# A change to a kernel

A Trainium2 kernel in Tile. Each change is traced through the code before it is run; then its result is given, and at the end why.

## The inputs

From the reference program:

~~~python
kernel_name = 'mk_gnn_resnorm_d1_gnn_r8_a28e6c'
def setup_inputs(seed: int=0):
    np.random.seed(seed)
    _w = jnp.asarray
    def _rec_inputs():
        import jax
        import jax.numpy as jnp
        _gk = jax.random.key(seed)
        x = -0.0005121 + 1.001 * jax.random.normal(jax.random.fold_in(_gk, 1), (6250, 64), jnp.float32)
        src = jax.random.randint(jax.random.fold_in(_gk, 2), (200000,), 0, 6250, jnp.int32)
        dst = jax.random.randint(jax.random.fold_in(_gk, 3), (200000,), 0, 6250, jnp.int32)
        _o = jnp.argsort(dst, stable=True)
        src = src[_o]
        dst = dst[_o]
        edge_attr_32 = 0.000196303 + 1.00016 * jax.random.normal(jax.random.fold_in(_gk, 11), (200000, 32), jnp.float32)
        edge_attr_9 = 1.05584e-05 + 1.00008 * jax.random.normal(jax.random.fold_in(_gk, 12), (200000, 9), jnp.float32)
        node_vec = 0.00452826 + 1.00397 * jax.random.normal(jax.random.fold_in(_gk, 14), (6250,), jnp.float32)
        return (x, src, dst, edge_attr_32, edge_attr_9, node_vec)
    x, src, dst, edge_attr_32, edge_attr_9, node_vec = _rec_inputs()
    def _L0_gnn_setup():
        import jax, jax.numpy as jnp
        import numpy as np
        N = 6250
        E = 100000
        F = 64
        M = 9
        D = 32
        H = 64
        AVG_DEG = E / N
        key = jax.random.key(seed)
        ks = jax.random.split(key, 14)
        features = jax.random.normal(ks[0], (N, F), jnp.float32)
        edge_index = jax.random.randint(ks[1], (2, E), 0, N)
        edge_attr = jax.random.normal(ks[2], (E, D), jnp.float32)
        edge_sh = jax.random.normal(ks[3], (E, M), jnp.float32)
        c_noise = jax.random.normal(ks[4], (N,), jnp.float32)
        W1 = jax.random.normal(ks[5], (D, H), jnp.float32) / np.sqrt(D)
        b1 = jnp.zeros((H,), jnp.float32)
        W2 = jax.random.normal(ks[6], (H, M), jnp.float32) / np.sqrt(H)
        b2 = jnp.zeros((M,), jnp.float32)
        W_tp = jax.random.normal(ks[7], (F, M, F), jnp.float32) / np.sqrt(F * M)
        Wn1 = jax.random.normal(ks[8], (1, H), jnp.float32)
        bn1 = jnp.zeros((H,), jnp.float32)
        Wn2 = jax.random.normal(ks[9], (H, 2 * F), jnp.float32) / np.sqrt(H)
        bn2 = jnp.zeros((2 * F,), jnp.float32)
        return dict(features=features, edge_index=edge_index, edge_attr=edge_attr, edge_sh=edge_sh, c_noise=c_noise, W1=W1, b1=b1, W2=W2, b2=b2, W_tp=W_tp, Wn1=Wn1, bn1=bn1, Wn2=Wn2, bn2=bn2)
    _L0_gnn_all = _L0_gnn_setup()
    _L0_gnn_in = {k: v for k, v in _L0_gnn_all.items() if k in ('W1', 'b1', 'W2', 'b2', 'W_tp', 'Wn1', 'bn1', 'Wn2', 'bn2')}
    del _L0_gnn_all
    return {'x': x, 'src': src, 'dst': dst, 'edge_attr_32': edge_attr_32, 'edge_attr_9': edge_attr_9, 'node_vec': node_vec, 'L0_gnn_W1': _L0_gnn_in['W1'], 'L0_gnn_b1': _L0_gnn_in['b1'], 'L0_gnn_W2': _L0_gnn_in['W2'], 'L0_gnn_b2': _L0_gnn_in['b2'], 'L0_gnn_W_tp': _L0_gnn_in['W_tp'], 'L0_gnn_Wn1': _L0_gnn_in['Wn1'], 'L0_gnn_bn1': _L0_gnn_in['bn1'], 'L0_gnn_Wn2': _L0_gnn_in['Wn2'], 'L0_gnn_bn2': _L0_gnn_in['bn2']}
~~~

## The kernel

This version passes the check below. Parts that the changes do not touch are left out, as marked.

~~~python
from contextlib import ExitStack
import concourse.bass as bass
import concourse.tile as tile
from concourse import mybir
from concourse._compat import with_exitstack
F32 = mybir.dt.float32
I32 = mybir.dt.int32
U8 = mybir.dt.uint8
F16 = mybir.dt.float16
F32R = mybir.dt.float32r
AF = mybir.ActivationFunctionType
ALU = mybir.AluOpType
AX = mybir.AxisListType
P = 128
N, F, M, D, H, E = 6250, 64, 9, 32, 64, 200000
NJ = 49
NPAD = P * NJ
NT = (E + P - 1) // P
KB = 16
NBLK = (NT + KB - 1) // KB
W = 7
KW = KB * W
ZT = 8
FB = 2
AHEAD = 5
LEAD = 2
LB = 2
Q = 5
J = 7
SPS = 4
SPG = range(7, NBLK, SPS)
SPR = P // SPS
EPS = 1e-5
KH = 8
NROW = NPAD + P
NACC = 4
def rows(ap, n):
    return bass.AP(tensor=ap.tensor, offset=ap.offset, ap=[[0, n]] + [list(s) for s in ap.ap])
def pair(q):
    return [g for g in (2 * q - 1, 2 * q) if 0 <= g < NBLK]
def picked(g):
    return Q - 2 if g in (0, NBLK - 1) else Q - (g % 40 != 30)
def tiles(g):
    return min(KB, NT - g * KB)
def even(pool, p, n, dt, **kw):
    per = 32
    return pool.tile([p, -(-n // per) * per], dt, **kw)[:, 0:n]
@with_exitstack
def gnn_resnorm_kernel(ctx: ExitStack, tc: tile.TileContext, x, src, dst, dst_row, ea, sh, cn,
                       w1, b1, w2, b2, wtp, wn1, bn1, wn2, bn2, out):
    nc = tc.nc
    consts = ctx.enter_context(tc.tile_pool(name="consts", bufs=1))
    dram = ctx.enter_context(tc.tile_pool(name="dram", bufs=1, space=bass.MemoryType.DRAM))
    src_i = consts.tile([P, NBLK * KB], I32)
    dst_i = consts.tile([P, NBLK * KB], I32)
    w1bd = consts.tile([P, 2 * H], F32)
# ... lines 57 to 59 left out
    wtc2 = consts.tile([P, 5, F], F32)
    flag_i = even(consts, 1, 1, I32, name="flag_i")
    gam = consts.tile([P, NJ, F], F32)
    xb = consts.tile([P, NJ, F], F32)
    eps = even(consts, P, 1, F32, name="eps")
    with ExitStack() as fast:
        loads = fast.enter_context(tc.tile_pool(name="loads", bufs=3))
        work = fast.enter_context(tc.tile_pool(name="work", bufs=2))
        gath = fast.enter_context(tc.tile_pool(name="gath", bufs=AHEAD + 1))
        keep = fast.enter_context(tc.tile_pool(name="keep", bufs=1))
        psum = fast.enter_context(tc.tile_pool(name="psum", bufs=1, space=bass.MemoryType.PSUM))
        late = fast.enter_context(tc.tile_pool(name="late", bufs=2))
        pzw = [psum.tile([P, 4 * P], F32, tag=f"pz{i}", name=f"pzw{i}") for i in range(2)]
        pxw = [psum.tile([P, 4 * P], F32, tag=f"px{i}", name=f"pxw{i}") for i in range(3)]
        px_at, px_read, px_n = [0], [0], [2]
        def px_next():
            px_at[0] = (px_at[0] + 1) % px_n[0]
            return pxw[px_at[0]]
        def nk_p():
            return pxw[px_read[0]][:, 4 * P - 8:4 * P - 8 + J]
        def wi_p():
            return pxw[px_read[0]][:, 4 * P - 16:4 * P - 16 + W]
        hs, hs_dma = {}, {}
        due, read_by = {}, {}
        def room(g):
            hs[g] = gath.tile([P, KB, F], F32, tag="hs", name=f"hs{g}")
            hs_dma[g] = []
            due[g] = list(range(g * KB + (g in SPG), g * KB + tiles(g) - picked(g)))
        def gather(g, left=1, after=None):
            if g >= NBLK:
                return
            for k in range(-(-len(due[g]) // left)):
                t = due[g].pop(0)
                d = nc.gpsimd.indirect_dma_start(
                    out=hs[g][:, t - g * KB, :], out_offset=None, in_=x,
                    in_offset=bass.IndirectOffsetOnAxis(ap=src_i[:, t:t + 1], axis=0))
                if k == 0 and after is not None:
                    tc.add_manual_dep(d.ins, after.ins.name, mybir.DependencyInfo(
                        mybir.DependencyClass.Sync, mybir.DependencyReason.DATA), reason="its turn")
                hs_dma[g].append(d)
        row_a = keep.tile([len(SPG), P], I32)
        x8 = x.bitcast(U8).rearrange("n c -> (n c)")
        def load_rows(g, e0):
            _, vs = nc.values_load_multi_w_load_instructions(
                row_a[SPG.index(g):SPG.index(g) + 1, e0:e0 + SPR], engines=[mybir.EngineType.SP],
                min_val=0, max_val=4 * F * (NPAD - 1),
                skip_runtime_bounds_check_because="src is below N, as for the gathers")
            for k in range(SPR):
                nc.sync.dma_start(hs[g][e0 + k:e0 + k + 1, 0, :].bitcast(U8), x8[bass.ds(vs[k], 4 * F)].unsqueeze(0))
        pace = {}
        def beats(g, units):
            if g < NBLK:
                pace.update(g=g, done=0.0, every=units / max(1, len(due[g])))
                pace["next"] = pace["every"] / 2
        def beat(units, mm):
            if not pace:
                return
            pace["done"] += units
            while due[pace["g"]] and pace["done"] >= pace["next"]:
                gather(pace["g"], len(due[pace["g"]]), mm)
                pace["next"] += pace["every"]
        def beats_end():
            g = pace.pop("g", None)
            if g is not None and due[g]:
                gather(g)
            pace.clear()
        ident = keep.tile([P, P], F32)
        ident2 = keep.tile([P, F], F32)
        w2p = keep.tile([P, D], F32)
        b2c = even(keep, P, 1, F32, name="b2c")
        xs_w = keep.tile([P, 2 * NJ * F + 64], F32R)
# ... lines 131 to 133 left out
        nf = keep.tile([P, 2 * P], F32)
# ... lines 135 to 137 left out
        ztw = keep.tile([P, 4 * 5 * KB * 8], F32)
# ... lines 139 to 145 left out
        C = NBLK * Q
        jl = even(keep, P, C, F32, name="jl")
        kd = dram.tile([C, P], F16, name="kd")
        cn_d = dram.tile([P, NJ], F32, name="cn_d")
# ... lines 150 to 152 left out
        wn2a = keep.tile([H + 1, 2 * F], F32)
        ht = [keep.tile([H + 1, 4, P], F32, name=f"ht{k}") for k in range(2)]
# ... lines 155 to 159 left out
            def take():
                nc.vector.tensor_copy(s_f[:, 0:(g2 - g0) * Q].rearrange("p (g k) -> p g k", k=Q),
                                      src_i.rearrange("p (g k) -> p g k", k=KB)[:, g0:g2, KB - Q:])
                if g1 == NBLK:
                    nc.vector.tensor_copy(s_f[:, (g2 - g0) * Q:], src_i[:, NT - Q:NT])
# ... lines 165 to 176 left out
        def keys_turn(g0, kf, kt, p_kt=None):
            c0 = g0 * Q
            if p_kt is None:
                p_kt = psum.tile([P, 2, 4 * P], F32, tag="p1", name=f"p_kt{g0}")[:, 0, 0:P]
            nc.tensor.transpose(p_kt[0:KC * Q], kf, ident)
            nc.scalar.copy(kt[0:KC * Q], p_kt[0:KC * Q])
            return lambda: nc.sync.dma_start(kd[c0:c0 + KC * Q, :], kt[0:KC * Q])
        def relative(k0, k1):
            nc.vector.tensor_sub(rel[:, k0:k1], dst_i[:, k0:k1], row_r[:, k0:k1])
            if k1 == NBLK * KB:
                nc.vector.memset(rel[:, NT:], 0.0)
                if E % P:
                    nc.vector.memset(rel[E % P:, NT - 1:NT], 0.0)
        row_r = gam.rearrange("p j f -> p (j f)")[:, NBLK * KB:2 * NBLK * KB].bitcast(I32)
        KC = (NBLK - LB) // -(-(NBLK - LB) * Q // P)
        KN = 10 * KB
        def setup(temp):
# ... lines 194 to 212 left out
            first_i = temp.tile([NBLK, KB], I32)
            cn_j = temp.tile([NJ, P], F32)
            def loads_behind(x_read):
                d = nc.sync.dma_start(src_i[:, AHEAD * KB:], src[:, AHEAD * KB:])
                tc.add_manual_dep(d.ins, x_read.ins.name, mybir.DependencyInfo(
# ... lines 218 to 231 left out
            lo_i = temp.tile([P, NBLK], I32)
            nc.gpsimd.iota(lo_i, pattern=[[P, NBLK // 2], [P, 2]], base=-P, channel_multiplier=0)
            n_i = temp.tile([P, 2 * P], I32)
            nc.gpsimd.iota(n_i, pattern=[[1, 2 * P]], base=0, channel_multiplier=0)
            sel_i = temp.tile([P, P], I32)
            nc.gpsimd.iota(sel_i, pattern=[[1, P]], base=0, channel_multiplier=-W)
            p_i = temp.tile([P, 1], I32)
            nc.gpsimd.iota(p_i, pattern=[[1, 1]], base=0, channel_multiplier=1)
            nk_i = temp.tile([P, J], I32)
# ... lines 241 to 245 left out
            pf = temp.tile([P, 1], F32)
# ... lines 247 to 251 left out
            ones = temp.tile([P, P], F32)
            nc.vector.memset(ones, 1.0)
            sel_a = temp.tile([P, P], F32)
            nc.vector.tensor_scalar(sel_a[0:KB], sel_i[0:KB], -0.5, None, op0=ALU.is_gt)
            sel = temp.tile([P, P], F32)
            nc.vector.scalar_tensor_tensor(sel[0:KB], sel_i[0:KB], W - 0.5, sel_a[0:KB],
                                           op0=ALU.is_lt, op1=ALU.mult)
            one = temp.tile([1, 1], F32)
            nc.vector.memset(one, 0.0)
            def keys_first(g, kf, pk, act=False):
                pk_t[g] = pk
                spread = []
                for t in range(picked(g)):
# ... lines 265 to 267 left out
                    if act:
                        nc.scalar.mul(dg, ident, kf[:, c:c + 1])
                    else:
                        nc.vector.tensor_scalar(dg, ident, kf[:, c:c + 1], None, op0=ALU.mult)
                    spread.append(lambda t=t, dg=dg: nc.tensor.matmul(pk_t[g][:, t, :], ones, dg,
# ... lines 273 to 275 left out
            def high(h):
                return nc.scalar.copy(xs[0][:, h], xh[h])
            def low(h):
                nc.vector.tensor_sub(xs[1][:, h], xh[h], xs[0][:, h].bitcast(F32))
# ... lines 280 to 282 left out
            pk_0 = psum.tile([P, 2, 2 * P], F32, tag="s", name="pk_0").rearrange("p s e -> p (s e)")
# ... lines 284 to 300 left out
            def numbers(k):
                nc.scalar.copy(pxw[k][:, 4 * P - 8:4 * P - 8 + J], nk)
                nc.scalar.copy(pxw[k][:, 4 * P - 16:4 * P - 16 + W], wi)
            pick(0, 0, [spread[0:2], [lambda: hidden(0)], spread[2:4]])
            gather(1, 3, read_by[0, 0])
            first_t = temp.tile([NBLK, KB], F32)
            nc.scalar.copy(first_t, first_i)
            pw_i = temp.tile([P, 1], I32)
            nc.vector.tensor_scalar(pw_i, pf, 147.0, None, op0=ALU.mult)
            nc.vector.tensor_scalar(pw_i, pw_i, 10, None, op0=ALU.logical_shift_right)
            pw = temp.tile([P, 1], F32)
# ... lines 312 to 314 left out
            row_f = temp.tile([P, len(SPG)], F32)
            nc.vector.tensor_scalar(row_f, src_i[:, SPG[0] * KB:NBLK * KB:SPS * KB], 4.0 * F, None, op0=ALU.mult)
            pick(0, 1)
            gather(1, 2, read_by[0, 1])
            p_row = pzw[0][0:len(SPG), 0:P]
# ... lines 320 to 326 left out
            cn_s = temp.tile([P, NJ], F32)
            nc.scalar.copy(cn_s, p_cn)
            nc.sync.dma_start(cn_d, cn_s)
            second(0)
            numbers(0)
            hots(1, 0, 1)
            kb = [ztw[:, k * P:k * P + KC * Q] for k in range(6)]
            for f in keys_of(LB, LB + KC, kb):
                f()
            pick(0, 2)
            gather(1, 1, read_by[0, 2])
            numbers(1)
# ... lines 339 to 342 left out
            kt = temp.tile([P, P], F16)
            def keys_out():
                keys_turn(LB, kb[0], kt, pzw[1][:, 0:P])()
            pick(1, 0, [[lambda: None] * 3 + [keys_out]])
            gather(2, 4, read_by[1, 0])
            load_keys(LB)
# ... lines 349 to 355 left out
            nc.sync.dma_start(b2r, rows(b2, P))
            for f in weights(0):
                f()
            nc.vector.memset(wtc2[F:P, 4], 0.0)
            zero = temp.tile([P, 1], F32)
# ... lines 361 to 363 left out
            hots(1, 2, 3)
            pick(1, 1)
            gather(2, 3, read_by[1, 1])
            second(1)
            windows(0)
            hots(1, 3, Q)
            numbers(2)
            pick(1, 2)
            gather(2, 2, read_by[1, 2])
            px_n[0] = 3
# ... lines 374 to 376 left out
            hots(2, 0, 1)
            for f in weights(1):
                f()
            hots(2, 1, 2)
            pick(1, 3)
            gather(2, 1, read_by[1, 3])
            relative(2 * KB, KN)
# ... lines 384 to 389 left out
        def reach(k):
            if k < 2:
                nc.vector.tensor_reduce(ext[:, k:k + 1], rel, AX.X, (ALU.max, ALU.min)[k])
                return
            at = late.tile([KB, NBLK], F32, tag="at", name="at", bufs=1)
            nc.vector.tensor_sub(at, first_f, lo[0:KB])
            nc.vector.memset(bad, 0.0)
            for i, op in enumerate((ALU.max, ALU.min)):
                nc.vector.tensor_reduce(ext[0:KB, 2 + i:3 + i], at, AX.X, op)
            for i, (n, lim, op) in enumerate(((P, W - 0.5, ALU.is_gt), (P, -0.5, ALU.is_lt),
                                              (KB, 2 * P - W + 0.5, ALU.is_gt), (KB, -0.5, ALU.is_lt))):
                nc.vector.tensor_scalar(bad[0:n, i:i + 1], ext[0:n, i:i + 1], lim, None, op0=op)
        def reach_all(p_bad):
            nc.tensor.matmul(p_bad, nf[:, 1:2], bad, start=True, stop=True)
            n_bad = late.tile([1, 1], F32, tag="nb", name="n_bad", bufs=1)
            def count():
                nc.vector.tensor_reduce(n_bad, p_bad, AX.X, ALU.add)
                nc.vector.tensor_copy(flag_i, n_bad)
            return count
        cb = {}
        def gate_load(j0):
            nj = min(4, NJ - j0)
            cb[j0] = loads.tile([H, 4, P], F32, tag="cb", name=f"cb{j0}", bufs=2)
            nc.sync.dma_start(cb[j0][:, :nj].rearrange("h j p -> h (j p)"), rows(cn_v[j0 * P:(j0 + nj) * P], H))
        def gate_hidden(j0):
            nj = min(4, NJ - j0)
            nc.scalar.activation(ht[j0 // 4 % 2][0:H, :nj], cb.pop(j0)[:, :nj], AF.Silu, bias=bn1c, scale=wn1c)
        def gate(j, pe):
            nc.vector.tensor_scalar(gam[:, j, :], pe[:, 0:F], 1.0, 0.25, op0=ALU.add, op1=ALU.mult)
            nc.vector.tensor_add(xb[:, j, :], xb[:, j, :], pe[:, F:2 * F])
# ... lines 420 to 422 left out
        def finish(j0, j1, sums):
            y = late.tile([P, j1 - j0, F], F32, tag="y", name=f"y{j0}")
            middle, end = finish_nodes(nc, late, eps, sums, y, gam[:, j0:j1, :], xb[:, j0:j1, :], j0)
            def store():
                o = end()
                stores.append(lambda: nc.sync.dma_start(out_v[:, j0:j1, :], o))
            ends.extend([middle, store])
        def finish_block(j, sums):
            y = late.tile([P, 1, F], F32, tag="y", name=f"y{j}")[:, 0]
            st = late.tile([P, 6], F32, tag="sq", name=f"st{j}")
            mv = late.tile([P, 2], F32, tag="mean", name=f"mv{j}")
            var = late.tile([P, 1], F32, tag="var", name=f"var{j}")
            def first():
                nc.vector.tensor_mul(y, sums, gam[:, j])
                nc.vector.tensor_add(y, y, xb[:, j])
            def spread():
                nc.vector.bn_stats(st, y)
                nc.vector.bn_aggr(mv, st)
                nc.scalar.activation(var, mv[:, 1:2], AF.Sqrt, bias=eps)
            def end():
                nc.vector.reciprocal(var, var)
                o = late.tile([P, 1, F], F32, tag="o", name=f"o{j}")
                nc.vector.tensor_scalar(o[:, 0], y, mv[:, 0:1], var, op0=ALU.subtract, op1=ALU.mult)
                nc.sync.dma_start(out_v[:, j:j + 1, :], o)
            return first, spread, end
        ea_t, sh_t, oh_t, kr_t, st, a, zs = {}, {}, {}, {}, {}, {}, {}
        def load(g):
            n = min(LB, NBLK - g)
            e = loads.tile([P, LB, KB * P // 4], F32, tag="ea", name=f"ea{g}")
            s = loads.tile([P, LB, KB, M], F32, tag="sh", name=f"sh{g}")
# ... lines 453 to 455 left out
            def part(a0, a1):
                nc.sync.dma_start(e[:, a0:a1, :], ea[g + a0:g + a1].rearrange("g p c -> p g c"))
            def rest():
                nc.sync.dma_start(s[:, :n].rearrange("p g k m -> p g (k m)"), sh[g:g + n].rearrange("g p c -> p g c"))
# ... lines 460 to 464 left out
        def near(g):
            n = min(LB, NBLK - g)
            o = loads.tile([P, LB * KB, W], F32, tag="oh", name=f"oh{g}")
            nc.vector.tensor_tensor(
                o[:, :n * KB, :], rel[:, g * KB:(g + n) * KB].unsqueeze(2).to_broadcast([P, n * KB, W]),
                (wi_p() if g > 2 else wi)[:, None, :].to_broadcast([P, n * KB, W]), op=ALU.is_equal)
            for i in range(n):
                oh_t[g + i] = o[:, i * KB:(i + 1) * KB, :]
        def load_keys(g):
            n = min(LB, NBLK - g)
            kr = loads.tile([P, LB, Q, P], F16, tag="kr", name=f"kr{g}", bufs=2)
            nc.sync.dma_start(kr[:, 0:n].rearrange("p g t e -> p (g t e)"),
                              rows(kd[g * Q:(g + n) * Q, :].rearrange("c e -> (c e)"), P))
            for i in range(n):
                kr_t[g + i] = kr[:, i, Q - picked(g + i):, :]
        p1_t = {}
        def hidden(g, act=True, beside=None):
            e = ea_t.pop(g)
            p1 = psum.tile([P, 2, 4 * P], F32, tag="p1", name=f"p1_{g}")
            p1_t[g] = p1
            if beside:
                beside(p1[:, :, 2 * P:])
            half = [p1[:, 0, 0:2 * P], p1[:, 1, 0:2 * P], pzw[0][:, 2 * P:], pzw[1][:, 2 * P:]]
            for s in range(2):
                for q in range(4):
                    mm = nc.tensor.matmul(half[q][s * H:(s + 1) * H].rearrange("p (c t e) -> p c t e", c=4, t=2),
                                     w1bd[q * D:(q + 1) * D, (q % 2) * H:(q % 2 + 1) * H],
                                     e[q * D:(q + 1) * D].rearrange("p (s t c e) -> p s c t e", s=2, t=2, c=4)[:, s],
                                     start=True, stop=True)
            beat(4.5, mm)
            st[g] = work.tile([P, 4, 2 * P], F32, tag="st", name=f"st{g}")
            if act:
                hidden_act(g)
        def hidden_act(g, parts=(0, 1, 2)):
            if 0 in parts:
                nc.scalar.activation(st[g][:, 0:2], p1_t.pop(g)[:, :, 0:2 * P], AF.Silu, bias=b1c)
            for q in range(2):
                if q + 1 not in parts:
                    continue
                nc.scalar.activation(st[g][:, 2 + q], pzw[q][:, 2 * P:], AF.Silu, bias=b1c)
        p2, p2s = {}, {}
        def second(g):
            s = st.pop(g)
            p2[g] = psum.tile([P, 2, 2 * P], F32, tag="s", name=f"p2_{g}")
            for c in range(KB // 4):
                mm = nc.tensor.matmul(p2[g][c * D:(c + 1) * D, 0, :].rearrange("p (q e) -> p q e", q=4), w2p,
                                 s[:, :, c * 2 * D:(c + 1) * 2 * D], start=True, stop=True)
            beat(3.4, mm)
            p2s[g] = work.tile([P, 2 * P], F32, tag="p2s", name=f"p2s{g}")
            nc.scalar.activation(p2s[g], p2[g][:, 0, :], AF.Identity, bias=b2c)
        def weights(g):
            p, v = p2.pop(g), p2s.pop(g)
            def part():
                nc.vector.transpose(p[:, 1, :], v)
                sw = p[:, 0, 0:KB * M].rearrange("p (t m) -> p t m", m=M)
                sh = sh_t.pop(g)
                for i in range(2):
                    nc.vector.tensor_mul(
                        sw.rearrange("p (q s t) m -> p q s t m", s=2, t=2)[:, :, i],
                        p[:, 1, :].rearrange("p (q t d) -> p q t d", q=4, t=2)[:, :, :, i * M:(i + 1) * M],
                        sh.rearrange("p (q s t) m -> p q s t m", s=2, t=2)[:, :, i])
                a[g] = work.tile([P, KB, M, W], F32, tag="a", name=f"a{g}")
                nc.vector.tensor_mul(a[g], oh_t.pop(g)[:, :, None, :].to_broadcast([P, KB, M, W]),
                                     sw.unsqueeze(3).to_broadcast([P, KB, M, W]))
            return [part]
        hot_k = {}
        pk_t = {}
        def hots(g, t0, t1):
            n_p = nk if g in pk_t else nk_p()
            for t in range(t0, min(t1, picked(g))):
                hot_k[g, t] = late.tile([P, J, P], F32R, tag="hot_k", name=f"hot_k{g}_{t}", bufs=7)
                keys = pk_t[g] if g in pk_t else kr_t[g]
                nc.vector.tensor_tensor(hot_k[g, t], keys[:, t, None, :].to_broadcast([P, J, P]),
                                        n_p.unsqueeze(2).to_broadcast([P, J, P]), op=ALU.is_equal)
        def pick(g, t, other=()):
            other = [f for fs in other for f in fs]
            q = picked(g) if g < NBLK else 0
            if t >= q:
                for f in other:
                    f()
                return
            px = px_next()[:, 0:F * J].rearrange("p (f l) -> p f l", l=J)
            for h in range(J):
                for i in range(2):
                    mm = nc.tensor.matmul(px.rearrange("p f l -> p (f l)"), hot_k[g, t][:, h, :],
                                     xs[i][:, h].rearrange("p f l -> p (f l)"),
                                     start=(h == 0 and i == 0), stop=(h == J - 1 and i == 1))
                    if i == 1 and other:
                        other.pop(0)()
                    beat(1, mm)
            for f in other:
                f()
            xm = late.tile([P, F, J], F32, tag="xm", name=f"xm{g}_{t}")
            c = (g + 1) * Q - q + t
            nc.vector.scalar_tensor_tensor(xm, li[:, None, :].to_broadcast([P, F, J]), jl[:, c:c + 1], px,
                                           op0=ALU.is_equal, op1=ALU.mult)
            px_read[0] = px_at[0]
            read_by[g, t] = nc.vector.tensor_reduce(hs[g][:, tiles(g) - q + t, :], xm, AX.X, ALU.add)
        def sums(g):
            z = zs[g] = zt[:, g % 4]
            if tiles(g) < KB:
                nc.vector.memset(z[:, :, tiles(g):, :], 0.0)
            return z
        def windows(g, k0s=None, last=None):
            nk = tiles(g)
            end = g == NBLK - 1
            hsg, ag = hs[g], a[g]
            z = zs[g] if g in zs else sums(g)
            for k0 in range(0, nk, ZT) if k0s is None else k0s:
                n = min(ZT, nk - k0)
                k1 = 0
                if last is not None:
                    n, k1 = (n, n - 1) if last else (n - 1, 0)
                pz = [pzw[k0 // ZT][:, 0:ZT // 2 * M * W].rearrange("p (k m w) -> p k m w", m=M, w=W)] * 2
                if end and last is not False:
                    pe = px_next()[:, 0:ZT // 2 * M * W].rearrange("p (k m w) -> p k m w", m=M, w=W)
                    pz = [pe if last else pz[0], pe]
                for k in range(k1, n):
                    v = k % 2
                    mm = nc.tensor.matmul(pz[v][v * F:(v + 1) * F, k // 2].rearrange("p m w -> p (m w)"),
                                          hsg[:, k0 + k, :], ag[:, k0 + k].rearrange("p m w -> p (m w)"),
                                          start=True, stop=True)
                    if k % 4 == 3:
                        beat(3.3, mm)
                    if k0 + k == 0:
                        for d in hs_dma.pop(g)[(g not in SPG):]:
                            tc.add_manual_dep(mm.ins, d.ins.name, mybir.DependencyInfo(
                                mybir.DependencyClass.Sync, mybir.DependencyReason.DATA), reason="rows of the group")
                for v in range(2):
                    for h in range(2):
                        k = k1 + (v - k1) % 2
                        if k >= n:
                            continue
                        copy = nc.vector.tensor_copy if last is False else nc.scalar.copy
                        copy(
                            z[h * F:(h + 1) * F, 0:5 - h, k0 + k:k0 + n:2, :].rearrange("p m k w -> p k m w"),
                            pz[v][v * F:(v + 1) * F, k // 2:(n + 1 - v) // 2, h:M:2, :])
        r, hot, carry, yt = {}, {}, {}, {}
        def halves(q, pr):
            n = len(pair(q))
            r[q] = work.tile([KW, 2, 2, F], F32R, tag="r", name=f"r{q}")
            nc.scalar.copy(r[q][:, 0:n, 0], pr)
            nc.vector.tensor_sub(r[q][:, 0:n, 1], pr, r[q][:, 0:n, 0].bitcast(F32))
            marks(q)
        def marks(q):
            for g in pair(q):
                if g in hot:
                    continue
                hot[g] = work.tile([KW, 2 * P], F32R, tag="c", name=f"c{g}")
                nc.vector.tensor_scalar(hot[g], nf[0:KW], nid[0:KW, g:g + 1], None, op0=ALU.is_equal)
        def project(q, pt=None):
            gs = pair(q)
            z = [zs.pop(g).rearrange("p c k w -> p c (k w)") for g in gs]
            if len(gs) == 1:
                pr = pt[0:KW, 0:F]
                for c in range(5):
                    nc.tensor.matmul(pr, z[0][:, c], wtc2[:, c, :], start=(c == 0), stop=(c == 4))
                return lambda: halves(q, pr.unsqueeze(1)), None
            if pt is None:
                pt = psum.tile([P, 2, 4 * P], F32, tag="p1", name=f"pt{q}")[:, 0, 0:KW]
            for c in range(5):
                for h in range(2):
                    mm = nc.tensor.matmul(pt[h * F:(h + 1) * F], wtc2[:, c, :], z[h][:, c], start=(c == 0), stop=(c == 4))
            beat(12, mm)
            rt = work.tile([P, KW], F32, tag="rt", name=f"rt{q}")
            def turn(rp):
                nc.tensor.transpose(rp, rt, ident)
                return lambda: halves(q, rp.rearrange("p (g f) -> p g f", g=2))
            return lambda: nc.scalar.copy(rt, pt), turn
        def place(q, pd):
            gs = pair(q)
            def part(k):
                nc.tensor.matmul(pd, r[q][:, k].rearrange("p s f -> p (s f)"), hot.pop(gs[k]),
                                 start=(k == 0), stop=(k == len(gs) - 1))
                if k == len(gs) - 1:
                    r.pop(q)
                    if q < NJ:
                        carry[q] = work.tile([P, P], F32, tag="carry", name=f"carry{q}")
                        nc.scalar.copy(carry[q], pd[:, P:2 * P])
                    if q > 0:
                        yt[q - 1] = work.tile([P, P], F32, tag="yt", name=f"yt{q}", bufs=3)
                        nc.vector.tensor_add(yt[q - 1], pd[:, 0:P], carry.pop(q - 1))
            return [lambda k=k: part(k) for k in range(len(gs))]
        def bring(j0, j1, py):
            return [lambda j=j: nc.tensor.matmul(py[:, j - j0], yt.pop(j), ident2, start=True, stop=True)
                    for j in range(j0, j1)]
        ps_t = {}
        turns = {}
        def nodes(i):
            if i == NBLK - 2:
                return place(i // 2 - 1, ps_t.pop(i)[:, 0])
            if i % 2 == 0 or i < 3:
                return []
            return place((i - 3) // 2, psum.tile([P, 2, 2 * P], F32, tag="s", name=f"ps{i}")[:, 0])
        def middle(i):
            j = i - 2
            q = (i - 6) // 2
            soon, reads, late_pu = [], [], []
            def beside(pu):
                if 0 <= j < NJ:
                    nc.tensor.matmul(pu[:, 0, 0:P], ht[j // 4 % 2][:, j % 4], wn2a, start=True, stop=True)
                    soon.append(lambda: gate(j, pu[:, 0, 0:P]))
                if i == 60:
                    reads.append(reach_all(pu[0:1, 1, P:P + 4]))
                if i % 2 == 1:
                    late_pu.append(pu[:, 0, P:P + KW])
                elif i - 1 in turns:
                    turn = turns.pop(i - 1)
                    if turn:
                        reads.append(turn(pu[0:KW, 0, P:2 * P]))
                if i % 2 == 0 and q >= 0 and q % FB == FB - 1:
                    py = pu[:, 1, 0:P].rearrange("p (j f) -> p j f", f=F)
                    for f in bring(q + 1 - FB, q + 1, py):
                        f()
                    reads.append(lambda: finish(q + 1 - FB, q + 1, py))
            hidden(i + 2, act=False, beside=beside)
            second(i + 1)
            hidden_act(i + 2)
            for f in soon:
                f()
            def projected():
                for pu in late_pu:
                    read, turns[i] = project(i // 2, pu)
                    read()
            return reads, projected
        def late_turn(i, q):
            ps_t[i] = psum.tile([P, 2, 2 * P], F32, tag="s", name=f"ps{i}")
            read = turns.pop(i - 1)(ps_t[i][0:KW, 1, 0:P])
            py = ps_t[i][:, 1, P:].rearrange("p (j f) -> p j f", f=F)
            for f in bring(q - 1, q + 1, py):
                f()
            read()
            finish(q - 1, q + 1, py)
        with tc.manual_schedule(), tc.tile_pool(name="temp", bufs=1) as temp:
            kb, kt = setup(temp)
            more_of = {2: keys_of(LB + KC, LB + 2 * KC, kb), 4: keys_of(LB + 2 * KC, LB + 3 * KC, kb),
                       8: keys_of(LB + 3 * KC, NBLK, kb),
                       6: [lambda k=k: relative(KN + k, min(KN + k + 352, NBLK * KB))
                           for k in range(0, NBLK * KB - KN, 352)]}
            tables = []
            for i in range(1, NBLK):
                if i + AHEAD < NBLK:
                    room(i + AHEAD)
                if i % LB == 0 and i + LB < NBLK:
                    near(i + LB)
                if i % LB == 1 and i + 1 + LB < NBLK:
                    load(i + 1 + LB)
                    load_keys(i + 1 + LB)
                if i % 4 == 3 and i + 1 < NJ:
                    gate_load(i + 1)
                for g in SPG:
                    if AHEAD - SPS < g - i <= AHEAD:
                        load_rows(g, (AHEAD - g + i) * SPR)
                while tables:
                    tables.pop()()
                while stores:
                    stores.pop(0)()
                beats(i + LEAD, 2 * J * picked(i + 1) + (21 if i % 2 == 0 else 33))
                more = []
                if i + 2 < NBLK:
                    more = [lambda: hots(i + 2, 0, 2)]
                pick(i + 1, 0, [nodes(i), more])
                if i + 2 < NBLK:
                    hots(i + 2, 2, 3)
                if 56 <= i <= 58:
                    reach(i - 56)
                if i == NBLK - 2:
                    break
                reads, projected = middle(i)
                if i % 4 == 1 and i - 1 < NJ:
                    gate_hidden(i - 1)
                pick(i + 1, 1, [weights(i + 1)])
                windows(i)
                for f in reads:
                    f()
                beside = more_of.pop(i, [])
                n = -(-len(beside) // (Q - 1))
                for t in range(2, Q + 1):
                    for f in beside[(t - 2) * n:(t - 1) * n]:
                        f()
                    if i + 2 < NBLK and t < Q:
                        hots(i + 2, t + 1, t + 2)
                    if t < Q:
                        pick(i + 1, t)
                    if t == 2:
                        projected()
                    if t == 2 and i == NBLK - 3:
                        late_turn(i + 1, NBLK // 2 - 4)
                    if t in (2, 3) and ends:
                        ends.pop(0)()
                beats_end()
                if i in (3, 5, 9):
                    tables.append(keys_turn(LB + KC * min((i - 1) // 2, 3), kb[0], kt))
            g = NBLK - 1
            q = NJ - 1
            second(g)
            nc.scalar.activation(root, eps, AF.Sqrt)
            windows(g - 1)
            pick(g, 1, [weights(g)])
            py = psum.tile([P, 1, F], F32, tag="s", name="py_l")
            for f in bring(q - 2, q - 1, py):
                f()
            finish(q - 2, q - 1, py)
            ends.pop(0)()
            sums(g)
            pt = psum.tile([P, 2, 4 * P], F32, tag="p1", name=f"pt{q}")
            read, turn = project(q, pt[:, 0, 0:KW])
            read()
            pick(g, 2, [[lambda: None] * 5 + [lambda: turn(pt[0:KW, 1, 0:P])()], ends])
            while stores:
                stores.pop(0)()
            py = psum.tile([P, 2, F], F32, tag="s", name="py")
            py = [py[:, b] for b in range(2)]
            def direct(b):
                if b == 0:
                    nc.tensor.matmul(py[0], carry.pop(q - 1), ident2, start=True, stop=False)
                for k, h in enumerate(pair(q)):
                    for s in range(2):
                        nc.tensor.matmul(py[b], hot[h][:, b * P:(b + 1) * P], r[q][:, k, s],
                                         start=(b == 1 and k == 0 and s == 0), stop=(b == 0 and k == 1 and s == 1))
            pick(g, 3)
            windows(g, [0])
            windows(g, [ZT], last=False)
            direct(0)
            windows(g, [ZT], last=True)
            direct(1)
            marks(NJ)
            bad_n = nc.values_load(flag_i[0:1, 0:1], min_val=0, max_val=4 * P,
                                   skip_runtime_bounds_check_because="a count of at most 4 P")
            z = zs.pop(g).rearrange("p c k w -> p c (k w)")
            pr = psum.tile([P, 2, 4 * P], F32, tag="p1", name="pr_n")
            for c in range(5):
                for k0, k1 in ((0, F), (F, KW)):
                    nc.tensor.matmul(pr[k0:k1, 0, 0:F], z[:, c, k0:k1], wtc2[:, c, :], start=(c == 0), stop=(c == 4))
            blocks = [finish_block(q - 1 + b, py[b]) for b in range(2)]
            blocks[0][0]()
            last = work.tile([KW, F], F32, tag="rt", name="last")
            nc.vector.tensor_copy(last, pr[0:KW, 0, 0:F])
            nc.tensor.matmul(py[1], hot[g][:, 0:P].bitcast(F32), last, start=False, stop=True)
            blocks[0][1]()
            blocks[1][0]()
            blocks[1][1]()
            for b in range(2):
                blocks[b][2]()
    with tc.If(bad_n > 0, label="general"):
        general_path(tc, dram, x, dst_row, ea, sh, src_i, dst_i, w1bd, b1c, w2bd, b2r, wtc2,
                     gam, xb, eps, out)
def finish_nodes(nc, work, eps, sums, y, gam, xb, tag):
    n = y.shape[1]
    nc.vector.tensor_mul(y, sums, gam)
    var = work.tile([P, n], F32, tag="var", name=f"var{tag}")
    def middle():
        nc.vector.tensor_add(y, y, xb)
        mean = work.tile([P, n], F32, tag="mean", name=f"mean{tag}")
        nc.vector.tensor_reduce(mean, y, AX.X, ALU.add)
        nc.vector.tensor_scalar(mean, mean, 1.0 / F, None, op0=ALU.mult)
        nc.vector.tensor_sub(y, y, mean.unsqueeze(2).to_broadcast([P, n, F]))
        sq = work.tile([P, n, F], F32, tag="sq", name=f"sq{tag}")
        nc.vector.tensor_mul(sq, y, y)
        nc.vector.tensor_reduce(var, sq, AX.X, ALU.add)
        nc.scalar.activation(var, var, AF.Sqrt, bias=eps, scale=1.0 / F)
    def end():
        nc.vector.reciprocal(var, var)
        o = work.tile([P, n, F], F32, tag="o", name=f"o{tag}")
        nc.vector.tensor_mul(o, y, var.unsqueeze(2).to_broadcast([P, n, F]))
        return o
    return middle, end
def general_path(tc, dram, x, dst_row, ea, sh, src_i, dst_i, w1bd, b1c, w2bd, b2r, wtc,
                 gam, xb, eps, out):
    nc = tc.nc
    with ExitStack() as ctx:
        loads = ctx.enter_context(tc.tile_pool(name="g_loads", bufs=2))
        work = ctx.enter_context(tc.tile_pool(name="g_work", bufs=1))
        keep = ctx.enter_context(tc.tile_pool(name="g_keep", bufs=1))
        psum = ctx.enter_context(tc.tile_pool(name="g_psum", bufs=1, space=bass.MemoryType.PSUM))
        jp = keep.tile([P, P], I32)
        nc.gpsimd.iota(jp, pattern=[[1, P]], base=0, channel_multiplier=-1)
        before = keep.tile([P, P], F32)
        nc.vector.tensor_scalar(before, jp, 0.0, None, op0=ALU.is_lt)
        spare_i = keep.tile([P, 1], I32)
        nc.gpsimd.iota(spare_i, pattern=[[1, 1]], base=NPAD, channel_multiplier=1)
        spare = keep.tile([P, 1], F32)
        nc.vector.tensor_copy(spare, spare_i)
        dst_f = keep.tile([P, NBLK * KB], F32)
        nc.vector.tensor_copy(dst_f, dst_i)
        to_spare = keep.tile([P, NBLK * KB], F32)
        nc.vector.tensor_scalar(to_spare, dst_f, -1.0, spare, op0=ALU.mult, op1=ALU.add)
        zero = work.tile([P, NROW * F // P], F32, tag="outer", name="zero")
        nc.vector.memset(zero, 0.0)
        acc = []
        for r in range(NACC):
            a = dram.tile([NROW, F], F32, name=f"acc{r}")
            nc.gpsimd.dma_start(a.rearrange("(p j) f -> p (j f)", p=P), zero)
            acc.append(a)
        for b in range(NBLK):
            c0 = b * KB
            nk = min(KB, NT - c0)
            ea_t = loads.tile([P, KB * P // 4], F32, tag="ea", name=f"g_ea{b}")
            nc.gpsimd.dma_start(ea_t, ea[b])
            sh_t = loads.tile([P, KB, M], F32, tag="sh", name=f"g_sh{b}")
            nc.gpsimd.dma_start(sh_t, sh[b].rearrange("p (k m) -> p k m", m=M))
            db = loads.tile([P, KB, P], I32, tag="db", name=f"g_db{b}", bufs=1)
            nc.gpsimd.dma_start(db.rearrange("p k e -> p (k e)"), rows(dst_row[b], P))
            st = []
            for i in range(2):
                p1 = psum.tile([P, KB * P // 4], F32, tag="mlp1", name=f"g_p1_{b}_{i}")
                nc.tensor.matmul(p1, w1bd[i * 64:(i + 1) * 64, :], ea_t[i * 64:(i + 1) * 64, :],
                                 start=True, stop=True)
                s = work.tile([P, KB * P // 4], F32, tag=f"st{i}", name=f"g_st{b}_{i}")
                nc.scalar.activation(s, p1, AF.Silu, bias=b1c)
                st.append(s)
            p2 = psum.tile([P, KB, M], F32, tag="mlp2", name=f"g_p2_{b}")
            for i in range(2):
                for c in range(KB // 4):
                    nc.tensor.matmul(p2.rearrange("p (i s c) m -> p i s c m", i=2, s=2)[:, i, :, c, :],
                                     st[i][:, c * P:(c + 1) * P], w2bd,
                                     start=True, stop=True)
            sw = work.tile([P, KB, M], F32, tag="sw", name=f"g_sw{b}")
            nc.vector.tensor_add(sw, p2, b2r[:, None, :].to_broadcast([P, KB, M]))
            nc.vector.tensor_mul(sw, sw, sh_t)
            same = work.tile([P, KB, P], F32, tag="same", name=f"g_same{b}")
            nc.vector.tensor_tensor(same, db, dst_i[:, c0:c0 + KB].unsqueeze(2).to_broadcast([P, KB, P]),
                                    op=ALU.is_equal)
            earlier = work.tile([P, KB, P], F32, tag="earlier", name=f"g_earlier{b}")
            nc.vector.tensor_mul(earlier, same, before[:, None, :].to_broadcast([P, KB, P]))
            cnt = work.tile([P, KB], F32, tag="cnt", name=f"g_cnt{b}")
            nc.vector.tensor_reduce(cnt, earlier, AX.X, ALU.max)
            off = work.tile([P, KB], F32, tag="off", name=f"g_off{b}")
            nc.vector.tensor_mul(off, cnt, to_spare[:, c0:c0 + KB])
            row = work.tile([P, KB], I32, tag="row", name=f"g_row{b}", bufs=2)
            nc.vector.tensor_add(row, off, dst_f[:, c0:c0 + KB])
            for h0 in range(0, nk, KH):
                i = (c0 + h0) // KH
                kh = min(KH, nk - h0)
                hsi = loads.tile([P, KH, F], F32, tag="hs", name=f"g_hs{i}")
                for k in range(kh):
                    t = c0 + h0 + k
                    nc.gpsimd.indirect_dma_start(
                        out=hsi[:, k, :], out_offset=None, in_=x,
                        in_offset=bass.IndirectOffsetOnAxis(ap=src_i[:, t:t + 1], axis=0))
                u = work.tile([P, KH, M, F], F32, tag="outer", name=f"g_u{i}")
                for k in range(0, kh, 4):
                    n = min(4, kh - k)
                    nc.vector.tensor_mul(
                        u[:, k:k + n],
                        hsi[:, k:k + n, None, :].to_broadcast([P, n, M, F]),
                        sw[:, h0 + k:h0 + k + n, :].unsqueeze(3).to_broadcast([P, n, M, F]))
                pm = psum.tile([P, KH, F], F32, tag="pm", name=f"g_pm{i}", bufs=2)
                for k in range(kh):
                    pz = psum.tile([P, 8, P], F32, tag="pz", name=f"g_pz{i}_{k}", bufs=2)
                    for c in range(4):
                        nc.tensor.matmul(pz[:, c, :], u[:, k, 2 * c:2 * c + 2, :], same[:, h0 + k, :],
                                         start=True, stop=True)
                    nc.tensor.matmul(pz[0:F, 4, :], u[:, k, M - 1, :], same[:, h0 + k, :],
                                     start=True, stop=True)
                    z = work.tile([P, 5, P], F32, tag="z", name=f"g_z{i}_{k}", bufs=2)
                    nc.scalar.copy(z[:, 0:4, :], pz[:, 0:4, :])
                    nc.vector.tensor_copy(z[0:F, 4, :], pz[0:F, 4, :])
                    for c in range(4):
                        nc.tensor.matmul(pm[:, k, :], z[:, c, :], wtc[:, c, :], start=(c == 0), stop=False)
                    nc.tensor.matmul(pm[:, k, :], z[0:F, 4, :], wtc[0:F, 4, :], start=False, stop=True)
                msg = work.tile([P, KH, F], F32, tag="msg", name=f"g_msg{i}", bufs=2)
                nc.scalar.copy(msg[:, :kh, :], pm[:, :kh, :])
                for k in range(kh):
                    nc.gpsimd.indirect_dma_start(
                        out=acc[k % NACC], in_=msg[:, k, :], in_offset=None,
                        out_offset=bass.IndirectOffsetOnAxis(ap=row[:, h0 + k:h0 + k + 1], axis=0),
                        compute_op=ALU.add)
        JC = 7
        out_v = out.rearrange("(j p) f -> p j f", p=P)
        acc_v = [a[0:NPAD, :].rearrange("(j p) f -> p j f", p=P) for a in acc]
        for j0 in range(0, NJ, JC):
            js = slice(j0, j0 + JC)
            a = [work.tile([P, JC, F], F32, tag=f"a{r}", name=f"g_a{r}_{j0}") for r in range(NACC)]
            for r in range(NACC):
                nc.gpsimd.dma_start(a[r], acc_v[r][:, js, :])
            nc.vector.tensor_add(a[0], a[0], a[1])
            nc.vector.tensor_add(a[2], a[2], a[3])
            nc.vector.tensor_add(a[0], a[0], a[2])
            middle, end = finish_nodes(nc, work, eps, a[0], a[0], gam[:, js, :], xb[:, js, :], f"g{j0}")
            middle()
            nc.gpsimd.dma_start(out_v[:, js, :], end())
_INS = ['x', 'src', 'dst', 'dst_row', 'ea', 'sh', 'cn', 'w1', 'b1', 'w2', 'b2', 'wtp',
        'wn1', 'bn1', 'wn2', 'bn2']
def kernel(x, src, dst, edge_attr_32, edge_attr_9, node_vec, L0_gnn_W1, L0_gnn_b1, L0_gnn_W2,
           L0_gnn_b2, L0_gnn_W_tp, L0_gnn_Wn1, L0_gnn_bn1, L0_gnn_Wn2, L0_gnn_bn2):
    import numpy as np
    import concourse.bacc as bacc
    from concourse.bass_utils import run_bass_kernel_spmd as run
    def padded(a, n, fill=0):
        a = np.asarray(a)
        p = np.full((n,) + a.shape[1:], fill, a.dtype)
        p[:a.shape[0]] = a
        return p
# ... lines 959 to 975 left out
    for name in _INS:
        a = np.ascontiguousarray(lay[name])
        arrays[f"in_{name}_dram"] = a
        args.append(nc.dram_tensor(f"in_{name}_dram", a.shape, mybir.dt.from_np(a.dtype),
                                   kind="ExternalInput").ap())
    args.append(nc.dram_tensor("out_dram", (NPAD, F), F32, kind="ExternalOutput").ap())
# ... lines 982 to 986 left out
~~~

## The check

Each version is built for the chip and then run in the instruction-level simulator with its race detector on. The run must end, and the outputs must be finite and agree with the reference within bounds. A version can fail by a data race, a semaphore race, a deadlock, NaN or inf, wrong values, a read of memory that it has not written, or a refusal by the build. The simulator fills memory that was never written with NaN and refuses most reads of bytes that still belong to an earlier tile. Tile gives a tile its slot at its first write; tiles of one tag take their slots in the order in which the code first writes them, while other ready work may be reordered; a deadlock over slots is found when the kernel is built.

## Change 1, to the kernel above

~~~diff
--- before.py
+++ after.py
@@ -678,11 +678,11 @@
                         f()
                     reads.append(lambda: finish(q + 1 - FB, q + 1, py))
             hidden(i + 2, act=False, beside=beside)
-            second(i + 1)
             hidden_act(i + 2)
             for f in soon:
                 f()
             def projected():
+                second(i + 1)
                 for pu in late_pu:
                     read, turns[i] = project(i // 2, pu)
                     read()
@@ -733,7 +733,7 @@
                 reads, projected = middle(i)
                 if i % 4 == 1 and i - 1 < NJ:
                     gate_hidden(i - 1)
-                pick(i + 1, 1, [weights(i + 1)])
+                pick(i + 1, 1)
                 windows(i)
                 for f in reads:
                     f()
@@ -745,10 +745,12 @@
                     if i + 2 < NBLK and t < Q:
                         hots(i + 2, t + 1, t + 2)
                     if t < Q:
-                        pick(i + 1, t)
+                        pick(i + 1, t, [weights(i + 1)] if t == 3 and i != NBLK - 3 else [])
                     if t == 2:
                         projected()
                     if t == 2 and i == NBLK - 3:
+                        for f in weights(i + 1):
+                            f()
                         late_turn(i + 1, NBLK // 2 - 4)
                     if t in (2, 3) and ends:
                         ends.pop(0)()
~~~

### Trace

1. Hunks. (a) `second(i + 1)` leaves its place between `hidden(i + 2, act=False, ...)` and `hidden_act(i + 2)`, and becomes the first line of `projected()`. It touches PSUM tag "s" (`p2_g`), `st`, `p2s` and a `beat(3.4, mm)`. (b) `pick(i + 1, 1, ...)` loses `weights(i + 1)`. (c) `pick(i + 1, t, ...)` gains it at t == 3, except at i = NBLK - 3, where it runs after `projected()` and before `late_turn`. It touches `p2`, `p2s`, `sh`, `oh`, `a`.

2. Constants: NT = 1563, NBLK = 98. The loop runs i = 1..96 and breaks at 96 before `middle`, so the changed lines run for i = 1..95.

3. Does Python find its names? `weights(g)` pops `p2[g]` and `p2s[g]` when called, not when its part runs. At t == 2, `projected()` runs `second(i + 1)`, which fills both. The t == 3 argument is built one trip later. At i = 95 the conditional gives `[]` at t == 3, and `weights(96)` is called after `projected()` at t == 2: one pop each. After the loop, `second(97)` and `weights(97)` are unchanged.

4. Does t == 3 always execute the part? `range(2, Q + 1)` is 2..5 and `t < Q` admits 3. `picked(i + 1)` is 4 or 5 for groups 2..96, so the matmul path runs and `other.pop(0)()` executes the part after h = 0, i = 1. It completes once per group.

5. Is `st` still held when a third is needed? Tag "st" has two slots. At trip i, `hidden_act(i + 2)` writes st{i+2} while st{i+1} is now still unread. st{i} was read by `second(i)` one trip earlier, so its slot is free. At i = 1: st2 and st3 live, st1 read by `second(1)` in setup. At i = 95: st96 and st97. Two slots are exactly enough.

6. PSUM tag "s" has one slot (`[P, 2, 2 * P]` F32 = 2048 bytes, one bank). Odd trip i = 3: `ps3` is written and read by the `place` parts inside `pick(4, 0)`; `p2_4` is written at t == 2 and last read in `weights(4)` during `pick(4, 3)`. The next holder, `ps5`, comes at trip 5, after `p2_5` of trip 4. No "s" tile is written between `second` and `weights`.

7. Last trip, i = 95: `late_turn(96, 45)` allocates `ps96` in the same slot. Had `weights(96)` remained at t == 3, `p2_96` would still have a reader behind `ps96`. The added `for f in weights(i + 1): f()` precedes `late_turn`, closing it. `turns.pop(95)` was set inside `projected()`, which still precedes it. `ps96` is next used by `nodes(96)`, before `second(97)`.

8. Does `hidden` clash with a delayed reader? `hidden(i + 2)` writes `p1` and `pzw[.][:, 2 * P:]`; `hidden_act` still drains them before `windows(i)` writes columns 0:252 of those banks. `second` reads only SBUF `st`. In `projected`, `project` uses `pu` at columns 3P.. of `p1`, a different bank from "s".

9. `a` has two slots. a{i+1} is now first written after `windows(i)` read a{i}; a{i-1} was consumed a trip ago. `windows(i + 1)` reads it next trip, after t == 3. For i = 95, `windows(96)` after the loop finds `a[96]`.

10. `sh` and `oh` have three slots for pairs. Their reader remains in trip i, before any later `load` or `near`. At i = 3, `load(6)` adds pair (6,7) while (4,5) is live: two pairs. Nothing is overwritten early.

11. Operands and banks: within `weights`, VectorE rewrites `p[:, 0]` after ScalarE's `Identity` read it; the chain `p2s` to transpose to multiply is tracked by Tile, which orders same-bank engine pairs. The Trainium skill's PSUM page makes such an overlap a collision, but the data dependency excludes it. Each multiply still has a single PSUM input.

12. Pacing: `beat` only shifts when gathers of group i + 2 are issued; `beats_end()` issues the remainder in the same trip. Each gather waits on a matmul already placed in PE order, so no cycle forms.

13. Lines of `keys_of`, `load` and `loads_behind` are partly omitted; the moves alter none of their calls.

14. Forecast: nothing found fails. The riskiest access is `ps96` over `p2_96`'s slot, closed by `weights(i + 1)` ahead of `late_turn`. A pass is expected.

Verdict before the run: it passes the check (chance of passing: 91 in 100).

### Result

The version passed the check. It also gave the right result on a Trainium2 chip.

## Why change 1 passed

A near version deadlocked:

~~~text
DeadlockException: Deadlock detected!
Tile ps96_27166 (needed by I-27167, InstMatmult from kernel.py::631) is waiting for a slot of tag 's' of pool 'psum' (bufs=1); all of that tag's slots are held by p2_96_27141.
If the tiles on a line above must be live at the same time, raise bufs= for their tag or give some of them another tag.
  line 982, in kernel: with tile.TileContext(nc) as tc:
~~~

From that version to this one:

~~~diff
--- before.py
+++ after.py
@@ -746,8 +746,10 @@
                         hots(i + 2, t + 1, t + 2)
                     if t < Q:
-                        pick(i + 1, t, [weights(i + 1)] if t == 3 else [])
+                        pick(i + 1, t, [weights(i + 1)] if t == 3 and i != NBLK - 3 else [])
                     if t == 2:
                         projected()
                     if t == 2 and i == NBLK - 3:
+                        for f in weights(i + 1):
+                            f()
                         late_turn(i + 1, NBLK // 2 - 4)
                     if t in (2, 3) and ends:
~~~

The tightest place is tag "s" of pool `psum`, with `bufs=1`. `second(i + 1)` now takes that slot at t == 2, and `weights(i + 1)` is its last reader at t == 3. On ordinary trips no other "s" tile is first written in between: the next `ps` tile comes in `nodes` of a later odd trip.

Trip i = 95 (`NBLK - 3`, NBLK = 98) is the exception. `late_turn(96, 45)` runs in t == 2, after `projected()`, and writes `ps96` under the same tag. The lines `for f in weights(i + 1): f()` ahead of `late_turn` issue the last reads of `p2_96` first, and the condition `i != NBLK - 3` keeps the second call away, where `p2.pop(g)` would find nothing.

The near version left `weights(96)` at t == 3, so `ps96` needed a slot whose release lay further on in the code. The message says so: `ps96_27166` is waiting, and the one slot is held by `p2_96_27141`. The needing `InstMatmult` is likely the transpose in `turn`, the first write that `late_turn` makes.

The deciding rule, that a tile waits for its tag's slot until the holder is released, comes from the message; the one slot and the order come from the code.

The trace in hindsight. The forecast was right. Step 7 decided it: it found `ps96` in the slot of `p2_96`, and the added loop ahead of `late_turn`.

Step 6 is false in "The next holder, ps5": after `p2_4` the slot goes to `p2_5`, in trip 4, then to `ps5`. Step 12 is false in "Each gather waits on a matmul already placed": the gathers that `beats_end` issues call `gather(g)` with `after=None`, so they have no such wait. Step 8 is false in "`second` reads only SBUF `st`": its matmuls also read `w2p`, and its activation reads `p2[g]` in PSUM and `b2c`. None of these affects the verdict.

The pass settles the doubts over slots in steps 5, 6, 9 and 10 for the build, and the chip run gave the right result. Step 13 left the omitted lines open and did not rest on them.

To carry over. When a producer and its last reader move later in a software-pipelined loop, check each one-slot tag on the special trips too: under `tc.manual_schedule()`, the last reader must be issued before any work on its engine that needs a later tile of that tag.
